# Sheaf edge stage: source-side message sums moved into the shared node-sum PSUM bank, with the per-tile vector adds and their semaphores removed

A Trainium2 kernel in raw Bass, reviewed for correctness before it was run.

## The reference

~~~python
import numpy as np
import jax
import jax.numpy as jnp
def _softmax(x, axis=-1):
    return jax.nn.softmax(x, axis=axis)
def _gelu(x):
    return jax.nn.gelu(x, approximate=True)
def _silu(x):
    return jax.nn.silu(x)
def _sigmoid(x):
    return jax.nn.sigmoid(x)
def _layernorm(x, axis=-1, eps=1e-05):
    m = jnp.mean(x, axis=axis, keepdims=True)
    v = jnp.var(x, axis=axis, keepdims=True)
    return (x - m) / jnp.sqrt(v + eps)
def _scatter_add(tgt, idx, src, axis=0):
    return tgt.at[idx].add(src)
def _segment_sum(src, seg, n):
    return jax.ops.segment_sum(src, seg, n)
kernel_name = 'mk_gnn_resnorm_d4_gnn_r32_336f22'
def setup_inputs(seed: int=0):
    np.random.seed(seed)
    _w = jnp.asarray
    def _rec_inputs():
        import jax
        import jax.numpy as jnp
        _gk = jax.random.key(seed)
        x = -0.0009044 + 1 * jax.random.normal(jax.random.fold_in(_gk, 1), (3125, 16), jnp.float32)
        _s = jax.random.randint(jax.random.fold_in(_gk, 2), (50000,), 0, 3125, jnp.int32)
        _d = jax.random.randint(jax.random.fold_in(_gk, 3), (50000,), 0, 3125, jnp.int32)
        _loop = jnp.arange(3125, dtype=jnp.int32)
        src = jnp.concatenate([_s, _d, _loop])
        dst = jnp.concatenate([_d, _s, _loop])
        _o = jnp.argsort(dst, stable=True)
        src = src[_o]
        dst = dst[_o]
        edge_attr_4 = 0.000714719 + 1.00021 * jax.random.normal(jax.random.fold_in(_gk, 11), (103125, 4), jnp.float32)
        edge_weight1 = jax.random.uniform(jax.random.fold_in(_gk, 13), (103125, 1), jnp.float32, 0.0, 1)
        node_vec1 = jax.random.uniform(jax.random.fold_in(_gk, 14), (3125, 1), jnp.float32, 0.0, 1)
        return (x, src, dst, edge_attr_4, edge_weight1, node_vec1)
    x, src, dst, edge_attr_4, edge_weight1, node_vec1 = _rec_inputs()
    def _L0_gnn_setup():
        import jax, jax.numpy as jnp
        import numpy as np
        N_NODES = 3125
        N_EDGES = 100000
        D_FEAT = 16
        key = jax.random.key(seed)
        kx, ke = jax.random.split(key)
        x = jax.random.normal(kx, (N_NODES, D_FEAT), dtype=jnp.float32)
        edge_index = jax.random.randint(ke, (2, N_EDGES), 0, N_NODES, dtype=jnp.int64)
        return {'x': x, 'edge_index': edge_index}
    _L0_gnn_all = _L0_gnn_setup()
    _L0_gnn_in = {k: v for k, v in _L0_gnn_all.items() if k in ()}
    del _L0_gnn_all
    def _L1_gnn_setup():
        import jax, jax.numpy as jnp
        import numpy as np
        STALK_DIM = 16
        N_NODES = 50000
        N_EDGES = 12500
        HIDDEN = 64
        key = jax.random.key(seed)
        k1, k2, k3, k4 = jax.random.split(key, 4)
        d = STALK_DIM
        x = jax.random.normal(k1, (N_NODES, d), dtype=jnp.float32)
        edge_index = jax.random.randint(k2, (2, N_EDGES), 0, N_NODES, dtype=jnp.int64)
        W1 = jax.random.normal(k3, (HIDDEN, 2 * d), dtype=jnp.float32) * (1.0 / np.sqrt(2 * d))
        b1 = jnp.zeros((HIDDEN,), dtype=jnp.float32)
        W2 = jax.random.normal(k4, (d, HIDDEN), dtype=jnp.float32) * (1.0 / np.sqrt(HIDDEN))
        b2 = jnp.zeros((d,), dtype=jnp.float32)
        return {'x': x, 'edge_index': edge_index, 'W1': W1, 'b1': b1, 'W2': W2, 'b2': b2}
    _L1_gnn_all = _L1_gnn_setup()
    _L1_gnn_in = {k: v for k, v in _L1_gnn_all.items() if k in ('W1', 'b1', 'W2', 'b2')}
    del _L1_gnn_all
    def _L2_gnn_setup():
        import jax, jax.numpy as jnp
        import numpy as np
        N_NODES = 3125
        N_EDGES = 100000
        FEAT = 16
        def gcn_conv(x, src, dst, W, b):
            n = x.shape[0]
            loop = jnp.arange(n, dtype=src.dtype)
            s = jnp.concatenate([src, loop])
            d = jnp.concatenate([dst, loop])
            deg = jax.ops.segment_sum(jnp.ones_like(d, dtype=x.dtype), d, num_segments=n)
            dinv = jnp.where(deg > 0, jax.lax.rsqrt(deg), 0.0)
            norm = dinv[s] * dinv[d]
            h = x @ W
            msg = h[s] * norm[:, None]
            out = jax.ops.segment_sum(msg, d, num_segments=n)
            return out + b
        key = jax.random.key(seed)
        k1, k2, k3, k4 = jax.random.split(key, 4)
        scale = 1.0 / np.sqrt(FEAT)
        return {'x': jax.random.normal(k1, (N_NODES, FEAT), dtype=jnp.float32), 'edge_index': jax.random.randint(k2, (2, N_EDGES), 0, N_NODES, dtype=jnp.int64) if jax.config.jax_enable_x64 else jax.random.randint(k2, (2, N_EDGES), 0, N_NODES, dtype=jnp.int32), 'W1': jax.random.normal(k3, (FEAT, 16), dtype=jnp.float32) * scale, 'b1': jnp.zeros((16,), dtype=jnp.float32), 'W2': jax.random.normal(k4, (16, FEAT), dtype=jnp.float32) * scale, 'b2': jnp.zeros((FEAT,), dtype=jnp.float32)}
    _L2_gnn_all = _L2_gnn_setup()
    _L2_gnn_in = {k: v for k, v in _L2_gnn_all.items() if k in ('W1', 'b1', 'W2', 'b2')}
    del _L2_gnn_all
    def _L3_gnn_setup():
        import jax, jax.numpy as jnp
        import numpy as np
        N, E = (50000, 25000)
        IN_NF, EDGE_NF, HID, OUT_NF, L = (16, 4, 128, 16, 4)
        def _lin(key, fan_in, fan_out):
            kw, kb = jax.random.split(key)
            bound = 1.0 / np.sqrt(fan_in)
            w = jax.random.uniform(kw, (fan_in, fan_out), jnp.float32, -bound, bound)
            b = jax.random.uniform(kb, (fan_out,), jnp.float32, -bound, bound)
            return (w, b)
        key = jax.random.key(seed)
        ks = jax.random.split(key, 16)
        h = jax.random.normal(ks[0], (N, IN_NF), jnp.float32)
        edge_index = jax.random.randint(ks[1], (2, E), 0, N, jnp.int32)
        edge_attr = jax.random.normal(ks[2], (E, EDGE_NF), jnp.float32)
        node_mask = jnp.ones((N, 1), jnp.float32)
        edge_mask = jnp.ones((E, 1), jnp.float32)
        emb_w, emb_b = _lin(ks[3], IN_NF, HID)
        out_w, out_b = _lin(ks[4], HID, OUT_NF)
        e1 = [_lin(jax.random.fold_in(ks[5], i), 2 * HID + EDGE_NF, HID) for i in range(L)]
        e2 = [_lin(jax.random.fold_in(ks[6], i), HID, HID) for i in range(L)]
        n1 = [_lin(jax.random.fold_in(ks[7], i), 2 * HID, HID) for i in range(L)]
        n2 = [_lin(jax.random.fold_in(ks[8], i), HID, HID) for i in range(L)]
        stk = lambda ps, j: jnp.stack([p[j] for p in ps])
        return {'h': h, 'edge_index': edge_index, 'edge_attr': edge_attr, 'node_mask': node_mask, 'edge_mask': edge_mask, 'emb_w': emb_w, 'emb_b': emb_b, 'edge_w1': stk(e1, 0), 'edge_b1': stk(e1, 1), 'edge_w2': stk(e2, 0), 'edge_b2': stk(e2, 1), 'node_w1': stk(n1, 0), 'node_b1': stk(n1, 1), 'node_w2': stk(n2, 0), 'node_b2': stk(n2, 1), 'out_w': out_w, 'out_b': out_b}
    _L3_gnn_all = _L3_gnn_setup()
    _L3_gnn_in = {k: v for k, v in _L3_gnn_all.items() if k in ('emb_w', 'emb_b', 'edge_w1', 'edge_b1', 'edge_w2', 'edge_b2', 'node_w1', 'node_b1', 'node_w2', 'node_b2', 'out_w', 'out_b')}
    del _L3_gnn_all
    return {'x': x, 'src': src, 'dst': dst, 'edge_attr_4': edge_attr_4, 'edge_weight1': edge_weight1, 'node_vec1': node_vec1, 'L1_gnn_W1': _L1_gnn_in['W1'], 'L1_gnn_b1': _L1_gnn_in['b1'], 'L1_gnn_W2': _L1_gnn_in['W2'], 'L1_gnn_b2': _L1_gnn_in['b2'], 'L2_gnn_W1': _L2_gnn_in['W1'], 'L2_gnn_b1': _L2_gnn_in['b1'], 'L2_gnn_W2': _L2_gnn_in['W2'], 'L2_gnn_b2': _L2_gnn_in['b2'], 'L3_gnn_emb_w': _L3_gnn_in['emb_w'], 'L3_gnn_emb_b': _L3_gnn_in['emb_b'], 'L3_gnn_edge_w1': _L3_gnn_in['edge_w1'], 'L3_gnn_edge_b1': _L3_gnn_in['edge_b1'], 'L3_gnn_edge_w2': _L3_gnn_in['edge_w2'], 'L3_gnn_edge_b2': _L3_gnn_in['edge_b2'], 'L3_gnn_node_w1': _L3_gnn_in['node_w1'], 'L3_gnn_node_b1': _L3_gnn_in['node_b1'], 'L3_gnn_node_w2': _L3_gnn_in['node_w2'], 'L3_gnn_node_b2': _L3_gnn_in['node_b2'], 'L3_gnn_out_w': _L3_gnn_in['out_w'], 'L3_gnn_out_b': _L3_gnn_in['out_b']}
def reference(x, src, dst, edge_attr_4, edge_weight1, node_vec1, L1_gnn_W1, L1_gnn_b1, L1_gnn_W2, L1_gnn_b2, L2_gnn_W1, L2_gnn_b1, L2_gnn_W2, L2_gnn_b2, L3_gnn_emb_w, L3_gnn_emb_b, L3_gnn_edge_w1, L3_gnn_edge_b1, L3_gnn_edge_w2, L3_gnn_edge_b2, L3_gnn_node_w1, L3_gnn_node_b1, L3_gnn_node_w2, L3_gnn_node_b2, L3_gnn_out_w, L3_gnn_out_b):
    import jax
    import jax.numpy as jnp
    def _L0_gnn_ref(x, edge_index):
        import jax, jax.numpy as jnp
        import numpy as np
        N_NODES = 3125
        N_EDGES = 100000
        D_FEAT = 16
        row = edge_index[0]
        col = edge_index[1]
        msg = jnp.take(x, col, axis=0)
        tmp = jnp.take(msg, col, axis=0)
        out = jax.ops.segment_sum(tmp, row, num_segments=x.shape[0])
        return out
    def _L1_gnn_ref(x, edge_index, W1, b1, W2, b2):
        import jax, jax.numpy as jnp
        import numpy as np
        STALK_DIM = 16
        N_NODES = 50000
        N_EDGES = 12500
        HIDDEN = 64
        d = x.shape[1]
        n = x.shape[0]
        src, dst = (edge_index[0], edge_index[1])
        xs, xd = (x[src], x[dst])
        def reflection(a, b):
            h = jax.nn.relu(jnp.concatenate([a, b], axis=1) @ W1.T + b1)
            return h @ W2.T + b2
        def householder(v):
            vn = v / jnp.maximum(jnp.linalg.norm(v, axis=1, keepdims=True), 1e-12)
            return jnp.eye(d, dtype=v.dtype)[None] - 2.0 * vn[:, :, None] * vn[:, None, :]
        F_s = householder(reflection(xs, xd))
        F_d = householder(reflection(xd, xs))
        L_sd = -jnp.einsum('eki,ekj->eij', F_s, F_d)
        ones_e = jnp.ones(src.shape[0], dtype=x.dtype)
        deg = jnp.zeros(n, dtype=x.dtype).at[src].add(ones_e).at[dst].add(ones_e)
        deg_inv_sqrt = 1.0 / jnp.sqrt(jnp.maximum(deg, 1e-05))
        coef = deg_inv_sqrt[src] * deg_inv_sqrt[dst]
        msg_s = coef[:, None] * jnp.einsum('eij,ej->ei', L_sd, xd)
        msg_d = coef[:, None] * jnp.einsum('eji,ej->ei', L_sd, xs)
        out = x - jnp.zeros_like(x).at[src].add(msg_s) - jnp.zeros_like(x).at[dst].add(msg_d)
        return jax.nn.relu(out)
    def _L2_gnn_ref(x, edge_index, W1, b1, W2, b2):
        import jax, jax.numpy as jnp
        import numpy as np
        N_NODES = 3125
        N_EDGES = 100000
        FEAT = 16
        def gcn_conv(x, src, dst, W, b):
            n = x.shape[0]
            loop = jnp.arange(n, dtype=src.dtype)
            s = jnp.concatenate([src, loop])
            d = jnp.concatenate([dst, loop])
            deg = jax.ops.segment_sum(jnp.ones_like(d, dtype=x.dtype), d, num_segments=n)
            dinv = jnp.where(deg > 0, jax.lax.rsqrt(deg), 0.0)
            norm = dinv[s] * dinv[d]
            h = x @ W
            msg = h[s] * norm[:, None]
            out = jax.ops.segment_sum(msg, d, num_segments=n)
            return out + b
        src, dst = (edge_index[0], edge_index[1])
        h = gcn_conv(x, src, dst, W1, b1)
        h = jax.nn.relu(h)
        out = gcn_conv(h, src, dst, W2, b2)
        return out
    def _L3_gnn_ref(h, edge_index, edge_attr, node_mask, edge_mask, emb_w, emb_b, edge_w1, edge_b1, edge_w2, edge_b2, node_w1, node_b1, node_w2, node_b2, out_w, out_b):
        import jax, jax.numpy as jnp
        import numpy as np
        N, E = (50000, 25000)
        IN_NF, EDGE_NF, HID, OUT_NF, L = (16, 4, 128, 16, 4)
        def _lin(key, fan_in, fan_out):
            kw, kb = jax.random.split(key)
            bound = 1.0 / np.sqrt(fan_in)
            w = jax.random.uniform(kw, (fan_in, fan_out), jnp.float32, -bound, bound)
            b = jax.random.uniform(kb, (fan_out,), jnp.float32, -bound, bound)
            return (w, b)
        row, col = (edge_index[0], edge_index[1])
        n = h.shape[0]
        h = h @ emb_w + emb_b
        for i in range(L):
            ef = jnp.concatenate([h[row], h[col], edge_attr], axis=1)
            ef = jax.nn.silu(ef @ edge_w1[i] + edge_b1[i])
            ef = jax.nn.silu(ef @ edge_w2[i] + edge_b2[i])
            ef = ef * edge_mask
            agg = jax.ops.segment_sum(ef, row, num_segments=n)
            nf = jnp.concatenate([h, agg], axis=1)
            nf = jax.nn.silu(nf @ node_w1[i] + node_b1[i])
            nf = nf @ node_w2[i] + node_b2[i]
            h = (h + nf) * node_mask
        out = (h @ out_w + out_b) * node_mask
        return out
    edge_index = jnp.stack([src, dst])
    x = _layernorm(x + _L0_gnn_ref(x, edge_index), axis=-1)
    x = _layernorm(x + _L1_gnn_ref(x, edge_index, L1_gnn_W1, L1_gnn_b1, L1_gnn_W2, L1_gnn_b2), axis=-1)
    x = _layernorm(x + _L2_gnn_ref(x, edge_index, L2_gnn_W1, L2_gnn_b1, L2_gnn_W2, L2_gnn_b2), axis=-1)
    x = _layernorm(x + _L3_gnn_ref(x, edge_index, edge_attr_4, node_vec1, edge_weight1, L3_gnn_emb_w, L3_gnn_emb_b, L3_gnn_edge_w1, L3_gnn_edge_b1, L3_gnn_edge_w2, L3_gnn_edge_b2, L3_gnn_node_w1, L3_gnn_node_b1, L3_gnn_node_w2, L3_gnn_node_b2, L3_gnn_out_w, L3_gnn_out_b), axis=-1)
    return x
_drawn_inputs = setup_inputs
def setup_inputs(seed=0):
    import zlib
    import numpy as np
    out = dict(_drawn_inputs(seed))
    spreads = {'L1_gnn_b1': (0.0, 0.701),
     'L1_gnn_b2': (0.0, 0.506),
     'L2_gnn_b1': (0.0, 0.1),
     'L2_gnn_b2': (0.0, 0.1)}
    factors = {'edge_attr_4': 8.0,
     'edge_weight1': 8.0,
     'L3_gnn_edge_b1': 8.0,
     'L3_gnn_edge_b2': 3.019,
     'L3_gnn_node_b1': 8.0,
     'L3_gnn_node_b2': 2.903,
     'L3_gnn_out_b': 6.313}
    for name, (base, spread) in spreads.items():
        noise = np.random.default_rng([zlib.crc32(name.encode()), seed]).standard_normal(out[name].shape)
        drawn = base * np.exp(spread * noise) if base else spread * noise
        out[name] = jnp.asarray(drawn.astype(out[name].dtype))
    for name, factor in factors.items():
        out[name] = (out[name] * factor).astype(out[name].dtype)
    return out
~~~

## The kernel before

This version passed the check below.

Parts that the change does not touch are left out, as marked.

~~~python
import math
from contextlib import ExitStack
import numpy as np
import concourse.bass as bass
from concourse import mybir
F32 = mybir.dt.float32
BF16 = mybir.dt.bfloat16
I32 = mybir.dt.int32
ALU = mybir.AluOpType
ACT = mybir.ActivationFunctionType
AX = mybir.AxisListType.X
P = 128
N = 3125
E = 103125
F = 16
HID = 128
LAYERS = 4
EA = 4
R1 = 64
BN = 125
BLOCKS = N // BN
COLS = -(-E // P)
LASTROW = E - (P - 1) * COLS
SUBS = 2
TILE = SUBS * P
GROUP = 4
NS = GROUP * SUBS
TURNS = -(-((E + BLOCKS * (TILE - 1)) // TILE) // GROUP)
TILES = TURNS * GROUP
NSUB = TILES * SUBS
ROWC = NSUB + 1
PADSRC = 4000
SC_HALF = 13
SC_TURNS = COLS // (2 * SC_HALF)
W_DST, W_REL, W_VALID, W_EW, W_ATTR, W_DLO, W_DHI, PW = 0, 1, 2, 3, 4, 8, 9, 10
AP9 = 9 * EA
T1W = 2 * R1 + F + 1
EPS_LN = 1e-5
# ... lines 39 to 57 left out
def layer_norm(nc, link, out, x, sq, st):
# ... lines 59 to 68 left out
    link(nc.vector.tensor_tensor(out, out, m.unsqueeze(2).to_broadcast(wide), ALU.mult))
def gather_half(nc, gp, m, i, h, idx, rows, table, gathered, rows_used, idx_ready, tiles_before=0, halves_before=0):
    half = NS // 2
    for used in rows_used:
        gp.wait_ge(used, tiles_before + (i * GROUP + (2 * h + 2)))
    gp.sem_inc(m.pool_steps, 1)
    nc.gpsimd.tensor_copy(idx[:, h * half:(h + 1) * half],
                          m.meta[:, bass.ds(i * NS + h * half, half), W_DST].bitcast(I32)).then_inc(idx_ready, 1)
    gp.wait_ge(idx_ready, halves_before + (i * 2 + (h + 1)))
    gp.sem_inc(m.pool_steps, 1)
    for u in (2 * h, 2 * h + 1):
        for s in range(u * SUBS, (u + 1) * SUBS):
            gp.indirect_dma_start(rows[:, s, :], None, table,
                                  bass.IndirectOffsetOnAxis(ap=idx[:, s:s + 1], axis=0)).then_inc(gathered[u], 16)
def one_hots(nc, m, rec, src=None, dst_low=None, dst_high=None):
    for s in range(SUBS):
# ... lines 85 to 93 left out
    return last
def flat(ap):
    return ap.rearrange("p o f -> p (o f)")
def block_of(eng, m, i, u):
    return eng.value_load(m.tile_block[0:1, bass.ds(i * GROUP + u, 1)], min_val=0, max_val=BLOCKS - 1)
class Mem:
# ... lines 100 to 104 left out
def sb(nc, ctx, name, shape, dt=F32):
    return ctx.enter_context(nc.sbuf_tensor(f"{ctx.name}_{name}", shape, dt))
def bank(nc, ctx, name):
    return ctx.enter_context(nc.psum_tensor(f"{ctx.name}_{name}", [P, 512], F32))
def sems(nc, ctx, names):
    own = [ctx.enter_context(nc.semaphore(f"{ctx.name}_{n}")) for n in names.split()]
# ... lines 111 to 117 left out
def pool_dma_sems(nc, ctx, names):
    return tuple(nc.alloc_semaphore(f"{ctx.name}_{n}") for n in names.split())
def sort_edges(nc, m, src, dst, edge_attr, edge_w):
    NBK = BLOCKS + 1
    with Stage("sort_edges") as ctx:
# ... lines 123 to 154 left out
        def _(sp):
# ... lines 156 to 168 left out
            for w in range(PW):
                sp.dma_start(m.slots.rearrange("(p c) w -> p (c w)", p=P)[:, w * ROWC:(w + 1) * ROWC],
                             zero_src).then_inc(zeroed, 16)
            sp.wait_ge(scat0, 16 * SC_HALF * SC_TURNS)
            sp.wait_ge(scat1, 16 * SC_HALF * SC_TURNS)
# ... lines 174 to 176 left out
        def _(gp):
# ... lines 178 to 190 left out
            nc.gpsimd.affine_select(out=m.row_masks[:, :], in_=m.row_masks[:, :], compare_op=ALU.is_ge, fill=0.0,
                                    base=3 * EA - 1, pattern=[[3 * EA, 3]],
                                    channel_multiplier=-1).then_inc(const_ready, 1)
            gp.wait_ge(zeroed, 16 * PW)
            with gp.Fori(0, SC_TURNS) as i:
                for h in range(2):
# ... lines 197 to 208 left out
        def _(act):
# ... lines 210 to 214 left out
            with act.Fori(1, SC_TURNS) as i:
                for h in range(2):
                    act.wait_ge(scattered[h], i * (16 * SC_HALF))
                    c = i * (2 * SC_HALF) + h * SC_HALF
                    nc.scalar.copy(rec_buf[:, h, :, :], rec[:, bass.ds(c, SC_HALF), :])
                    nc.scalar.copy(row_buf[:, h, :], row[:, bass.ds(c, SC_HALF)]).then_inc(copied, 1)
        @block.vector
        def _(dve):
# ... lines 223 to 294 left out
def first_pass(nc, m, x, dst):
    with Stage("first_pass") as ctx:
# ... lines 297 to 324 left out
        def _(sp):
            sp.dma_start(yidx[:, :], dst[0:N].rearrange("(p b) -> p b", p=BN)).then_inc(yidx_in, 16)
            sp.dma_start(m.x[:, :, :], x.rearrange("(b p) f -> p b f", p=BN)).then_inc(m.x_in, 16)
            sp.wait_ge(y_in, 16 * BLOCKS)
            sp.wait_ge(ones_set, 1)
# ... lines 330 to 343 left out
        def _(gp):
            gp.wait_ge(yidx_in, 16)
            gp.wait_ge(ones_set, 1)
            for b in range(BLOCKS):
                gp.indirect_dma_start(ynode[:, b, 0:F], None, x,
                                      bass.IndirectOffsetOnAxis(ap=yidx[:, b:b + 1], axis=0)).then_inc(y_in, 16)
            gp.wait_ge(y_out, 16)
            with gp.Fori(0, TURNS) as i:
# ... lines 352 to 354 left out
        def _(dve):
# ... lines 356 to 373 left out
            def build(i, u):
                dve.wait_ge(summed, i * GROUP + (u + 1))
                tile = slice(u * SUBS, (u + 1) * SUBS)
                one_hots(nc, m, rec[:, tile, :], oh[:, tile, :], dlo[:, tile, :], dhi[:, tile, :]).then_inc(tile_ready, 1)
            def add(i, u):
                blk = block_of(dve, m, i, u)
                dve.wait_ge(summed, i * GROUP + (u + 1 + GROUP))
                acc = flat(m.acc[:, bass.ds(blk, 1), :])
                nc.vector.tensor_tensor(acc, acc, psY[u % 2][0:BN, 0:F + 1], ALU.add).then_inc(added, 1)
                dve.wait_ge(added, i * GROUP + (u + 1 + 2))
            def turn(i, before):
                records(i)
                build(i, 0)
# ... lines 387 to 405 left out
        def _(pe):
# ... lines 407 to 411 left out
            with pe.Fori(0, TURNS) as i:
                pe.wait_ge(attr_ready, i + 1)
                for u in range(GROUP):
                    pe.wait_ge(tile_ready, i * GROUP + (u + 1))
                    pe.wait_ge(copied, i * GROUP + (u + 1))
                    for s in range(SUBS):
# ... lines 418 to 426 left out
                    pe.wait_ge(gathered[u], i * 32 + 32)
                    pe.wait_ge(added, i * GROUP + (u + 1))
                    for s in range(SUBS):
                        last = nc.tensor.matmul(psY[u % 2][0:BN, 0:F + 1], oh[:, u * SUBS + s, :],
                                                yg[:, u * SUBS + s, :], start=(s == 0), stop=(s == SUBS - 1))
                    last.then_inc(summed, 1)
            nc.tensor.matmul(psD[0:BN, 0:BLOCKS], zero[:, 0:BN], zero[:, 0:BLOCKS], start=False, stop=True,
                             skip_group_check=True).then_inc(deg_done, 1)
        @block.scalar
        def _(act):
# ... lines 437 to 464 left out
def nodes_before_l1(nc, m, w):
    with Stage("nodes_before_l1") as ctx:
# ... lines 467 to 473 left out
        to_dst = sb(nc, ctx, "rows_of_dst", [BN, BLOCKS, T1W])
        pT = [bank(nc, ctx, f"xT_psum{k}") for k in range(2)]
        pW = [bank(nc, ctx, f"project_psum{k}") for k in range(2)]
        (var_ready, root_ready, step, w_zero, w_in, bd_zero, bd_in, b2_in, x_ready, transposed, copied, projected, drained,
         deg_ready, deg_root, tab_ready, tab_out) = sems(
            nc, ctx, "var_ready root_ready norm_step w_zero w_in bd_zero bd_in b2_in x_ready xT_psum_ready xT_ready "
            "projected drained deg_ready deg_root table_ready table_out")
        block = ctx.enter_context(nc.Block())
        @block.sync
        def _(sp):
            sp.wait_ge(w_zero, 1)
            w1, b1, w2, b2 = w["L1_gnn_W1"], w["L1_gnn_b1"], w["L1_gnn_W2"], w["L1_gnn_b2"]
            with nc.allow_non_contiguous_dma(reason="a small weight, transposed"):
                for k, part in enumerate((0, 1, 1, 0)):
                    sp.dma_start(w1_sb[0:F, k, :], w1[:, part * F:(part + 1) * F].rearrange("h f -> f h")).then_inc(w_in, 16)
                for k in (0, 3):
# ... lines 490 to 505 left out
        def _(dve):
            link = Links(dve, step)
            dve.wait_ge(m.x_in, 16)
            link(nc.vector.tensor_tensor(m.x[:, :, :], m.x[:, :, :], m.acc[:, :, 0:F], ALU.add))
            norm_steps(nc, dve, link, m, m.x[:, :, :], sq[:, :, :], st, var_ready, root_ready)
            link(nc.vector.memset(xo[:, :, :], 1.0))
            nc.vector.tensor_copy(xo[:, :, 0:F], m.x[:, :, :]).then_inc(x_ready, 1)
            link(nc.vector.tensor_tensor(deg[:, :], m.acc[:, :, F], m.deg_dst[:, :], ALU.add))
            nc.vector.tensor_scalar(deg[:, :], deg[:, :], 1e-5, None, ALU.max).then_inc(deg_ready, 1)
            dve.wait_ge(deg_root, 1)
# ... lines 516 to 549 left out
                                 w1_sb[:, :, :].rearrange("p k h -> p (k h)"), start=True, stop=True).then_inc(projected, 1)
def sheaf_edges(nc, m):
    PAIR = [P, NS, 2, F]
    with Stage("sheaf_edges") as ctx:
        idx = sb(nc, ctx, "index_buf", [P, NS], I32)
        rows = sb(nc, ctx, "rows_gathered", [P, NS, T1W])
        ohT = sb(nc, ctx, "one_hot_chunk", [BN, GROUP * TILE], BF16)
        rec = sb(nc, ctx, "turn_records", [P, NS, PW])
        hid = sb(nc, ctx, "hidden", [P, 2, TILE])
        xs = sb(nc, ctx, "x_src_dst", [P, NS, 2, F + 1])
        vu = sb(nc, ctx, "reflectors", [P, NS, 2, F])
        w = sb(nc, ctx, "reflected_once", [P, NS, 2, F])
        msg = sb(nc, ctx, "messages", [P, NS, 2, F])
        msg_src = sb(nc, ctx, "messages_to_src", [P, NS, F])
        prod = sb(nc, ctx, "products", [P, NS, 2, F])
        dots = sb(nc, ctx, "dots", [P, NS, 2])
        rcp = sb(nc, ctx, "two_over_norm", [P, NS, 2])
        coef = sb(nc, ctx, "coefficients", [P, NS])
        low = sb(nc, ctx, "dst_low", [P, NS])
        dist = sb(nc, ctx, "distance", [P, NS, BN])
        oh = sb(nc, ctx, "one_hot_src", [P, NS, BN])
        dlo = sb(nc, ctx, "one_hot_dst_low", [P, NS, BN])
        dhi = sb(nc, ctx, "one_hot_dst_high", [P, NS, BLOCKS])
        wide = sb(nc, ctx, "messages_by_block", [P, NS, BLOCKS, F])
        zero = sb(nc, ctx, "zero_square", [P, BLOCKS * F], BF16)
        psZ = [bank(nc, ctx, f"hidden_psum{k}") for k in range(2)]
        psV, psX = bank(nc, ctx, "reflector_psum"), bank(nc, ctx, "x_src_psum")
        psS = [bank(nc, ctx, f"src_sum_psum{k}") for k in range(2)]
        psD = bank(nc, ctx, "dst_sum_psum")
        (idx_ready, chunk0, chunk1, z_done, z_ready, hid_ready, hid_used, turn_psum, turn_in, x_in,
         math_done, math_step, tile_ready, summed, added, zeroed, d_done,
         act_step, low_ready, gates) = sems(
            nc, ctx, "idx_ready chunk_in0 chunk_in1 z_done z_ready hid_ready hid_used turn_psum "
            "turn_in x_dst_in math_done math_step tile_ready summed added zeroed d_done act_step low_ready gates")
        gathered = pool_dma_sems(nc, ctx, "gathered0 gathered1 gathered2 gathered3")
        chunk_in = (chunk0, chunk1)
        block = ctx.enter_context(nc.Block())
        @block.sync
        def _(sp):
            load_chunks(nc, sp, m, ohT, chunk_in, z_done)
        @block.gpsimd
        def _(gp):
            with gp.Fori(0, TURNS) as i:
                for h in range(2):
                    gather_half(nc, gp, m, i, h, idx, rows, m.tab1, gathered, (z_done, x_in), idx_ready)
        @block.tensor
        def _(pe):
            pe.sem_inc(z_done, GROUP)
            pe.sem_inc(hid_used, 2)
            pe.sem_inc(summed, GROUP)
            pe.wait_ge(zeroed, 2)
            nc.tensor.matmul(psD[0:BN, 0:BLOCKS * F], zero[:, 0:BN], zero[:, :], start=True, stop=False,
                             skip_group_check=True)
            def hidden(i, u):
                blk = block_of(pe, m, i, u)
                pe.wait_ge(hid_ready, i * GROUP + (u + 1))
                cols = slice(u * TILE, (u + 1) * TILE)
                if u % 2 == 0:
                    pe.wait_ge(chunk_in[u // 2], i * 16 + 16)
                for k in range(3):
                    nc.tensor.matmul(psZ[u % 2][:, 0:TILE], flat(m.rows1[:, bass.ds(blk, 1), k, 0:2 * R1]),
                                     ohT[:, cols], start=(k == 0), stop=False, skip_group_check=True)
                pe.wait_ge(gathered[u], i * 32 + 32)
                for s in range(SUBS):
                    last = nc.tensor.matmul(psZ[u % 2][:, s * P:(s + 1) * P], rows[:, u * SUBS + s, 0:2 * R1],
                                            m.ident[:, :], start=False, stop=(s == SUBS - 1), is_transpose=True,
                                            skip_group_check=True)
                last.then_inc(z_ready, 1)
                for s in range(u * SUBS, (u + 1) * SUBS):
                    for k in range(3):
                        last = nc.tensor.matmul(psX[:, s * (F + 1):(s + 1) * (F + 1)], ohT[:, s * P:(s + 1) * P],
                                                flat(m.rows1[:, bass.ds(blk, 1), k, 2 * R1:T1W]),
                                                start=(k == 0), stop=(k == 2))
                last.then_inc(z_done, 1)
            def reflectors(i, u):
                pe.wait_ge(hid_ready, i * GROUP + (u + 1 + 2))
                for s in range(SUBS):
                    out = psV[:, (u * SUBS + s) * 2 * F:(u * SUBS + s + 1) * 2 * F]
                    nc.tensor.matmul(out, m.ones3[:, :], m.b2_parts[:, 0:2 * F], start=True, stop=False)
                    last = nc.tensor.matmul(out, hid[:, u % 2, s * P:(s + 1) * P], m.w2_pair[:, :], start=False, stop=True)
                last.then_inc(hid_used, 1)
            def sums(i, u):
                pe.wait_ge(tile_ready, i * GROUP + (u + 1))
                pe.wait_ge(low_ready, i * GROUP + (u + 1))
                pe.wait_ge(added, i * GROUP + (u + 1))
                for s in range(u * SUBS, (u + 1) * SUBS):
                    nc.tensor.matmul(psS[u % 2][0:BN, 0:F], oh[:, s, :], msg_src[:, s, :],
                                     start=(s % SUBS == 0), stop=(s % SUBS == SUBS - 1))
                    last = nc.tensor.matmul(psD[0:BN, 0:BLOCKS * F], dlo[:, s, :],
                                            wide[:, s, :, :].rearrange("p b f -> p (b f)"),
                                            start=False, stop=False, skip_group_check=True)
                last.then_inc(summed, 1)
            def turn(i, summing):
                pe.wait_ge(turn_in, i + 1)
                for u in range(GROUP):
                    hidden(i, u)
                    if summing is not None:
                        sums(summing, u)
                    if u:
                        reflectors(i, u - 1)
                reflectors(i, GROUP - 1)
            turn(0, None)
            turn(1, None)
            with pe.Fori(2, TURNS) as i:
                turn(i, i - 2)
            for i in (TURNS - 2, TURNS - 1):
                for u in range(GROUP):
                    sums(i, u)
            nc.tensor.matmul(psD[0:BN, 0:BLOCKS * F], zero[:, 0:BN], zero[:, :], start=False, stop=True,
                             skip_group_check=True).then_inc(d_done, 1)
        @block.scalar
        def _(act):
            act.sem_inc(hid_ready, 2)
            act.sem_inc(x_in, GROUP)
            act.sem_inc(turn_in, 1)
            def lows(i):
                nc.scalar.copy(low[:, :], m.meta[:, i * NS:(i + 1) * NS, W_DLO] if isinstance(i, int)
                               else m.meta[:, bass.ds(i * NS, NS), W_DLO]).then_inc(act_step, 1)
                act.wait_ge(act_step, i * (1 + GROUP) + 1)
            def one_hot_low(i, u):
                tile = slice(u * SUBS, (u + 1) * SUBS)
                for s in range(u * SUBS, (u + 1) * SUBS):
                    last = nc.scalar.activation(dist[:, s, :], m.iota[:, 0:BN], ACT.Abs, bias=low[:, s:s + 1], scale=-1.0)
                last.then_inc(act_step, 1)
                act.wait_ge(act_step, i * (1 + GROUP) + (u + 2))
                act.wait_ge(summed, i * GROUP + (u + 1))
                nc.scalar.activation(dlo[:, tile, :], dist[:, tile, :], ACT.Relu, bias=1.0, scale=-1.0).then_inc(low_ready, 1)
            def turn(i, before):
                if before is not None:
                    lows(before)
                for u in range(GROUP):
                    act.wait_ge(z_ready, i * GROUP + (u + 1))
                    act.wait_ge(hid_used, i * GROUP + (u + 1))
                    nc.scalar.activation(hid[:, u % 2, :], psZ[u % 2][:, 0:TILE], ACT.Relu).then_inc(hid_ready, 1)
                    if before is not None:
                        one_hot_low(before, u)
                act.wait_ge(math_done, i + 1)
                for u in range(GROUP):
                    act.wait_ge(gathered[u], i * 32 + 32)
                    tile = slice(u * SUBS, (u + 1) * SUBS)
                    nc.scalar.copy(xs[:, tile, 1, :], rows[:, tile, 2 * R1:T1W]).then_inc(x_in, 1)
                act.wait_ge(hid_used, i * GROUP + (GROUP + 2))
                act.wait_ge(z_done, i * GROUP + (GROUP + GROUP))
                nc.scalar.copy(xs[:, :, 0, :], psX[:, 0:NS * (F + 1)].rearrange("p (s f) -> p s f", s=NS))
                nc.scalar.copy(vu[:, :, :, :], psV[:, 0:NS * 2 * F].rearrange("p (s q f) -> p s q f", s=NS, q=2))\
                    .then_inc(turn_in, 1)
            turn(0, None)
            with act.Fori(1, TURNS) as i:
                turn(i, i - 1)
            lows(TURNS - 1)
            for u in range(GROUP):
                one_hot_low(TURNS - 1, u)
        @block.vector
        def _(dve):
            link = Links(dve, math_step)
            link(nc.vector.memset(zero[:, :], 0.0))
            link(nc.vector.memset(m.acc[:, :, :], 0.0))
            dve.sem_inc(zeroed, 2)
            dve.sem_inc(added, 2)
            dve.sem_inc(math_done, 1)
            PER, first = 17, link.n
            tt, V = nc.vector.tensor_tensor, nc.vector
            def spread(a):
                return a.unsqueeze(3).to_broadcast(PAIR)
            def reflect(i):
                dve.wait_ge(turn_in, i + 2)
                link(tt(prod[:, :, :, :], vu[:, :, :, :], vu[:, :, :, :], ALU.mult))
                link(V.tensor_reduce(rcp[:, :, :], prod[:, :, :, :], AX, ALU.add))
                link(V.tensor_scalar(rcp[:, :, :], rcp[:, :, :], 1e-24, 0.5, ALU.max, ALU.mult))
                link(V.reciprocal(rcp[:, :, :], rcp[:, :, :]))
                yield
                link(tt(prod[:, :, :, :], vu[:, :, :, :], xs[:, :, :, 0:F], ALU.mult))
                link(V.tensor_reduce(dots[:, :, :], prod[:, :, :, :], AX, ALU.add))
                link(tt(dots[:, :, :], dots[:, :, :], rcp[:, :, :], ALU.mult))
                link(tt(prod[:, :, :, :], vu[:, :, :, :], spread(dots[:, :, :]), ALU.mult))
                yield
                for q in range(2):
                    last = tt(w[:, :, 1 - q, :], xs[:, :, q, 0:F], prod[:, :, q, :], ALU.subtract)
                link(last)
                link(tt(prod[:, :, :, :], vu[:, :, :, :], w[:, :, :, :], ALU.mult))
                link(V.tensor_reduce(dots[:, :, :], prod[:, :, :, :], AX, ALU.add))
                link(tt(dots[:, :, :], dots[:, :, :], rcp[:, :, :], ALU.mult))
                yield
                link(tt(prod[:, :, :, :], vu[:, :, :, :], spread(dots[:, :, :]), ALU.mult))
                tt(coef[:, :], xs[:, :, 0, F], xs[:, :, 1, F], ALU.mult)
                link(tt(w[:, :, :, :], w[:, :, :, :], prod[:, :, :, :], ALU.subtract))
                link(tt(msg[:, :, :, :], w[:, :, :, :],
                        coef[:, :].unsqueeze(2).unsqueeze(3).to_broadcast(PAIR), ALU.mult))
                dve.sem_inc(math_done, 1)
                link(V.tensor_copy(rec[:, :, :], m.meta[:, i * NS:(i + 1) * NS, :] if isinstance(i, int)
                                   else m.meta[:, bass.ds(i * NS, NS), :]))
                link(tt(dhi[:, :, :], m.iota[:, 0:BLOCKS].unsqueeze(1).to_broadcast([P, NS, BLOCKS]),
                        rec[:, :, W_DHI].unsqueeze(2).to_broadcast([P, NS, BLOCKS]), ALU.is_equal))
                yield
            def build(i, u):
                dve.wait_ge(summed, i * GROUP + (u + 1))
                tile = slice(u * SUBS, (u + 1) * SUBS)
                one_hots(nc, m, rec[:, tile, :], oh[:, tile, :])
                nc.vector.tensor_copy(msg_src[:, tile, :], msg[:, tile, 0, :])
                for s in range(u * SUBS, (u + 1) * SUBS):
                    last = tt(wide[:, s, :, :], dhi[:, s, :].unsqueeze(2).to_broadcast([P, BLOCKS, F]),
                              msg[:, s, 1, :].unsqueeze(1).to_broadcast([P, BLOCKS, F]), ALU.mult)
                last.then_inc(tile_ready, 1)
            def add(i, u):
                blk = block_of(dve, m, i, u)
                dve.wait_ge(summed, i * GROUP + (u + 1 + GROUP))
                acc = flat(m.acc[:, bass.ds(blk, 1), 0:F])
                nc.vector.tensor_tensor(acc, acc, psS[u % 2][0:BN, 0:F], ALU.add).then_inc(added, 1)
                dve.wait_ge(added, i * GROUP + (u + 1 + 2))
            def turn(i, before):
                link.base, link.n = i * PER + first, 0
                for u, _ in enumerate(reflect(i)):
                    if before is not None:
                        add(before, u)
                for u in range(GROUP):
                    build(i, u)
                assert link.n == PER, link.n
            turn(0, None)
            dve.sem_inc(gates, 1)
            with dve.Fori(1, TURNS) as i:
                turn(i, i - 1)
            for u in range(GROUP):
                add(TURNS - 1, u)
            link.base, link.n = first + PER * TURNS, 0
            dve.wait_ge(d_done, 1)
            link(nc.vector.tensor_tensor(m.acc[:, :, 0:F], m.acc[:, :, 0:F],
                                         psD[0:BN, 0:BLOCKS * F].rearrange("p (b f) -> p b f", b=BLOCKS), ALU.add))
def load_chunks(nc, sp, m, ohT, chunk_in, used, atT=None):
    with sp.Fori(0, TURNS) as i:
        for h in range(2):
            sp.wait_ge(used, i * GROUP + (2 * h + 2))
            cols = slice(h * 2 * TILE, (h + 1) * 2 * TILE)
            sp.dma_start(ohT[:, cols], m.ohT[bass.ds(i, 1), :, cols].rearrange("o p c -> (o p) c")).then_inc(chunk_in[h], 16)
            if atT is not None:
                sp.dma_start(atT[:, cols],
                             m.atT[bass.ds(i, 1), :, cols].rearrange("o p c -> (o p) c")).then_inc(chunk_in[h], 16)
def residual_norm(nc, m, name, add, relu=False):
    with Stage(name) as ctx:
        sq = sb(nc, ctx, "squares", [BN, BLOCKS, F])
        st = sb(nc, ctx, "row_stats", [BN, 3, BLOCKS])
        var_ready, root_ready, step = sems(nc, ctx, "var_ready root_ready norm_step")
        block = ctx.enter_context(nc.Block())
        @block.vector
        def _(dve):
            link = Links(dve, step)
            if relu:
                link(nc.vector.tensor_tensor(sq[:, :, :], m.x[:, :, :], add[:, :, 0:F], ALU.add))
                link(nc.vector.tensor_scalar(sq[:, :, :], sq[:, :, :], 0.0, None, ALU.max))
                link(nc.vector.tensor_tensor(m.x[:, :, :], m.x[:, :, :], sq[:, :, :], ALU.add))
            else:
                link(nc.vector.tensor_tensor(m.x[:, :, :], m.x[:, :, :], add[:, :, 0:F], ALU.add))
            norm_steps(nc, dve, link, m, m.x[:, :, :], sq[:, :, :], st, var_ready, root_ready)
        @block.scalar
        def _(act):
            root(nc, act, st[:, 2, :], var_ready, root_ready)
def conv_nodes_in(nc, m, name, w_dram, x_in):
    with Stage(name) as ctx:
        wt = sb(nc, ctx, "weight", [F, F])
        xT = sb(nc, ctx, "xT", [F, N])
        rest = sb(nc, ctx, "rest", [BN, BLOCKS, F])
        pT = [bank(nc, ctx, f"xT_psum{k}") for k in range(2)]
        pW = bank(nc, ctx, "project_psum")
        w_in, deg_ready, deg_root, transposed, copied, projected, step = sems(
            nc, ctx, "w_in deg_ready deg_root xT_psum_ready xT_ready projected step")
        block = ctx.enter_context(nc.Block())
# ... lines 815 to 818 left out
        def _(pe):
            transpose_nodes(nc, pe, m, x_in, F, pT, xT, transposed, copied)
            pe.wait_ge(w_in, 16)
            pe.wait_ge(copied, -(-BLOCKS // 4))
# ... lines 823 to 841 left out
def conv_edges(nc, m, name, b_dram, out, last_conv):
    with Stage(name) as ctx:
# ... lines 844 to 850 left out
        bias = sb(nc, ctx, "bias", [BN, F])
        psG = [bank(nc, ctx, f"row_psum{k}") for k in range(2)]
        psD = bank(nc, ctx, "sum_psum")
        (b_in, chunk0, chunk1, low_step, hot_ready, fetched, spread_done, summed, zeroed, d_done, step) = sems(
            nc, ctx, "b_in chunk_in0 chunk_in1 low_step hot_ready fetched spread_done summed zeroed d_done step")
        chunk_in = (chunk0, chunk1)
        block = ctx.enter_context(nc.Block())
        @block.sync
# ... lines 859 to 862 left out
        def _(gp):
            with gp.Fori(0, TURNS) as i:
                for h in range(2):
                    gp.wait_ge(summed, i * GROUP + (2 * h + 2))
                    gp.sem_inc(m.pool_steps, 1)
                    half = slice(h * NS // 2, (h + 1) * NS // 2)
                    nc.gpsimd.tensor_copy(low[:, half], m.meta[:, bass.ds(i * NS + h * (NS // 2), NS // 2), W_DLO])\
                        .then_inc(low_step, 1)
                    gp.wait_ge(low_step, i * 2 + (h + 1))
# ... lines 872 to 877 left out
        def _(pe):
            pe.sem_inc(fetched, GROUP)
            pe.sem_inc(summed, GROUP)
            pe.wait_ge(zeroed, 1)
            nc.tensor.matmul(psD[0:BN, 0:BLOCKS * F], zero[:, 0:BN], zero[:, :], start=True, stop=False,
                             skip_group_check=True)
            def fetch(i, u):
                blk = block_of(pe, m, i, u)
                pe.wait_ge(spread_done, i * GROUP + (u + 1))
                if u % 2 == 0:
                    pe.wait_ge(chunk_in[u // 2], i * 16 + 16)
                for s in range(SUBS):
                    for k in range(3):
                        c = (u * SUBS + s) * P
                        last = nc.tensor.matmul(psG[u % 2][:, s * F:(s + 1) * F], ohT[:, c:c + P],
                                                flat(m.rows2[:, bass.ds(blk, 1), k, :]), start=(k == 0), stop=(k == 2))
                last.then_inc(fetched, 1)
            def sums(i, u):
                pe.wait_ge(spread_done, i * GROUP + (u + 1 + 2))
                pe.wait_ge(hot_ready, i * GROUP + (u + 1))
                for s in range(SUBS):
                    last = nc.tensor.matmul(psD[0:BN, 0:BLOCKS * F], dlo[:, u * SUBS + s, :],
                                            wide[:, u * SUBS + s, :, :].rearrange("p b f -> p (b f)"),
                                            start=False, stop=False, skip_group_check=True)
                last.then_inc(summed, 1)
            for u in range(GROUP):
# ... lines 904 to 911 left out
            nc.tensor.matmul(psD[0:BN, 0:BLOCKS * F], zero[:, 0:BN], zero[:, :], start=False, stop=True,
                             skip_group_check=True).then_inc(d_done, 1)
        @block.vector
        def _(dve):
            link = Links(dve, step)
            nc.vector.memset(zero[:, :], 0.0).then_inc(zeroed, 1)
            dve.sem_inc(spread_done, 2)
            with dve.Fori(0, TURNS) as i:
# ... lines 920 to 932 left out
            link.base, link.n = 2 * TURNS, 0
            dve.wait_ge(d_done, 1)
            dve.wait_ge(b_in, 16)
            full = [BN, BLOCKS, F]
# ... lines 937 to 942 left out
CHUNK = 500
CHUNKS = [(c, min(CHUNK, N - c)) for c in range(0, N, CHUNK)]
# ... lines 945 to 975 left out
def egnn_layers(nc, m, w):
    W_DMAS = 8 + 9 + 3
    with Stage("egnn") as ctx:
# ... lines 979 to 1010 left out
        NC = len(CHUNKS)
        def before(i, u, lag):
            return (i, u - lag) if u >= lag else (i - 1, u - lag + GROUP)
        def pipeline(eng, steps):
# ... lines 1015 to 1028 left out
        def _(sp):
            with sp.Fori(0, LAYERS) as l:
# ... lines 1031 to 1048 left out
                with sp.Fori(0, TURNS) as i:
                    for h in range(2):
                        sp.wait_ge(z_done, l * TILES + i * GROUP + (2 * h + 2))
                        cols = slice(h * 2 * TILE, (h + 1) * 2 * TILE)
                        sp.dma_start(ohT[:, cols], m.ohT[bass.ds(i, 1), :, cols].rearrange("o p c -> (o p) c"))\
# ... lines 1054 to 1066 left out
        def _(pe):
# ... lines 1068 to 1070 left out
            with pe.Fori(0, LAYERS) as l:
# ... lines 1072 to 1085 left out
                def hidden(i, u):
                    t = l * TILES + i * GROUP
                    blk = block_of(pe, m, i, u)
                    pe.wait_ge(hid_ready, t + (u + 1))
                    cols = slice(u * TILE, (u + 1) * TILE)
                    if u % 2 == 0:
# ... lines 1092 to 1098 left out
                    for s in range(SUBS):
                        last = nc.tensor.matmul(psZ[u % 2][:, s * P:(s + 1) * P], q_got[:, u * SUBS + s, :], m.ident[:, :],
                                                start=False, stop=(s == SUBS - 1), is_transpose=True, skip_group_check=True)
                    last.then_inc(z_done, 1)
                def features(i, u):
                    t = l * TILES + i * GROUP
                    pe.wait_ge(ef_ready, t + (u + 1))
                    pe.wait_ge(hid_ready, t + (u + 1 + 2))
                    for s in range(SUBS):
                        out = psY[u % 2][:, s * HID:(s + 1) * HID]
                        nc.tensor.matmul(out, m.ones3[:, :], m.b2_parts[:, :], start=True, stop=False)
                        last = nc.tensor.matmul(out, hid[:, u % 2, s * P:(s + 1) * P], w_2[:, :], start=False, stop=True)
                    last.then_inc(hid_used, 1)
                def sums(i, u):
                    t = l * TILES + i * GROUP
                    pe.wait_ge(added, t + (u + 1))
                    pe.wait_ge(hot_ready, t + (u + 1))
                    pe.wait_ge(ef_ready, t + (u + 1 + 2))
# ... lines 1117 to 1133 left out
        def _(act):
# ... lines 1135 to 1138 left out
            with act.Fori(0, LAYERS) as l:
# ... lines 1140 to 1144 left out
                def hidden(i, u):
                    t = l * TILES + i * GROUP
                    act.wait_ge(z_done, t + (u + 1 + GROUP))
                    act.wait_ge(hid_used, t + (u + 1))
                    nc.scalar.activation(hid[:, u % 2, :], psZ[u % 2][:, 0:TILE], ACT.Silu, bias=biases[:, 0:1])\
                        .then_inc(hid_ready, 1)
                def features(i, u):
                    t = l * TILES + i * GROUP
                    act.wait_ge(hid_used, t + (u + 1 + 2))
                    act.wait_ge(summed, t + (u + 1))
                    nc.scalar.activation(ef[:, u % 2, :, :].rearrange("p s h -> p (s h)"), psY[u % 2][:, 0:SUBS * HID],
# ... lines 1156 to 1164 left out
        def _(dve):
# ... lines 1166 to 1169 left out
            LAYER_STEPS = 14 + 4 * BLOCKS + NC + TURNS
            with dve.Fori(0, LAYERS) as l:
# ... lines 1172 to 1196 left out
                def add(i, u):
# ... lines 1198 to 1200 left out
                    to = agg[:, bass.ds(blk * BN, BN)]
                    nc.vector.tensor_tensor(to, to, psS[u % 2][:, 0:BN], ALU.add).then_inc(added, 1)
                    dve.wait_ge(added, t + (u + 1 + 2))
                pipeline(dve, (build, add))
                dve.sem_inc(edges_done, 1)
# ... lines 1206 to 1256 left out
def program(nc, t, out):
    m = Mem()
    with Stage("kept") as ctx:
# ... lines 1260 to 1270 left out
        m.x_in = ctx.enter_context(nc.semaphore("x_in"))
# ... lines 1272 to 1282 left out
        m.tab3 = nc.dram_tensor("egnn_table_of_dst", (N, HID), F32).ap()
        m.tab1 = nc.dram_tensor("sheaf_table_of_dst", (N, T1W), F32).ap()
        m.pool_steps = ctx.enter_context(nc.semaphore("pool_steps"))
        m.slots = nc.dram_tensor("slot_table", (P * ROWC, PW), F32).ap()
        m.ytab = nc.dram_tensor("y_table", (N, F + 1), F32).ap()
        m.ohT = nc.dram_tensor("one_hot_src_T", (TURNS, BN, GROUP * TILE), BF16).ap()
        m.atT = nc.dram_tensor("attr_parts_T", (TURNS, AP9, GROUP * TILE), BF16).ap()
# ... lines 1290 to 1302 left out
def kernel(**inputs):
# ... lines 1304 to 1307 left out
    for name, a in inputs.items():
        a = np.ascontiguousarray(a)
        arrays["in_" + name] = a
        t[name] = nc.dram_tensor("in_" + name, a.shape, mybir.dt.from_np(a.dtype), kind="ExternalInput").ap()
    out = nc.dram_tensor("out_x", (N, F), F32, kind="ExternalOutput").ap()
# ... lines 1313 to 1315 left out
~~~

## The change

The stage sums each edge's two messages onto its source and destination nodes. Both sums now accumulate in one PSUM bank, `psD`: the source matmul writes the 16 columns of its tile's block, picked by a block number loaded on the tensor engine, and the destination matmul still covers all 400 columns. This drops the two `psS` banks, the `add` step on the vector engine with its `added` handshake, and the zeroing of `m.acc`. The accumulated bank is copied once into `m.acc` at the end, and `reflect` becomes a plain function.

~~~diff
--- before.py
+++ after.py
@@ -573,15 +573,13 @@
         wide = sb(nc, ctx, "messages_by_block", [P, NS, BLOCKS, F])
         zero = sb(nc, ctx, "zero_square", [P, BLOCKS * F], BF16)
         psZ = [bank(nc, ctx, f"hidden_psum{k}") for k in range(2)]
         psV, psX = bank(nc, ctx, "reflector_psum"), bank(nc, ctx, "x_src_psum")
-        psS = [bank(nc, ctx, f"src_sum_psum{k}") for k in range(2)]
-        psD = bank(nc, ctx, "dst_sum_psum")
-        (idx_ready, chunk0, chunk1, z_done, z_ready, hid_ready, hid_used, turn_psum, turn_in, x_in,
-         math_done, math_step, tile_ready, summed, added, zeroed, d_done,
-         act_step, low_ready, gates) = sems(
-            nc, ctx, "idx_ready chunk_in0 chunk_in1 z_done z_ready hid_ready hid_used turn_psum "
-            "turn_in x_dst_in math_done math_step tile_ready summed added zeroed d_done act_step low_ready gates")
+        psD = bank(nc, ctx, "node_sum_psum")
+        (idx_ready, chunk0, chunk1, z_done, z_ready, hid_ready, hid_used, turn_in, x_in,
+         math_done, math_step, tile_ready, summed, zeroed, d_done, act_step, low_ready) = sems(
+            nc, ctx, "idx_ready chunk_in0 chunk_in1 z_done z_ready hid_ready hid_used "
+            "turn_in x_dst_in math_done math_step tile_ready summed zeroed d_done act_step low_ready")
         gathered = pool_dma_sems(nc, ctx, "gathered0 gathered1 gathered2 gathered3")
         chunk_in = (chunk0, chunk1)
         block = ctx.enter_context(nc.Block())
         @block.sync
@@ -596,9 +594,10 @@
         def _(pe):
             pe.sem_inc(z_done, GROUP)
             pe.sem_inc(hid_used, 2)
             pe.sem_inc(summed, GROUP)
-            pe.wait_ge(zeroed, 2)
+            pe.wait_ge(zeroed, 1)
+            by_block = psD[0:BN, 0:BLOCKS * F].rearrange("p (b f) -> p b f", b=BLOCKS)
             nc.tensor.matmul(psD[0:BN, 0:BLOCKS * F], zero[:, 0:BN], zero[:, :], start=True, stop=False,
                              skip_group_check=True)
             def hidden(i, u):
                 blk = block_of(pe, m, i, u)
@@ -628,14 +627,14 @@
                     nc.tensor.matmul(out, m.ones3[:, :], m.b2_parts[:, 0:2 * F], start=True, stop=False)
                     last = nc.tensor.matmul(out, hid[:, u % 2, s * P:(s + 1) * P], m.w2_pair[:, :], start=False, stop=True)
                 last.then_inc(hid_used, 1)
             def sums(i, u):
+                blk = block_of(pe, m, i, u)
                 pe.wait_ge(tile_ready, i * GROUP + (u + 1))
                 pe.wait_ge(low_ready, i * GROUP + (u + 1))
-                pe.wait_ge(added, i * GROUP + (u + 1))
                 for s in range(u * SUBS, (u + 1) * SUBS):
-                    nc.tensor.matmul(psS[u % 2][0:BN, 0:F], oh[:, s, :], msg_src[:, s, :],
-                                     start=(s % SUBS == 0), stop=(s % SUBS == SUBS - 1))
+                    nc.tensor.matmul(flat(by_block[:, bass.ds(blk, 1), :]), oh[:, s, :], msg_src[:, s, :],
+                                     start=False, stop=False, skip_group_check=True)
                     last = nc.tensor.matmul(psD[0:BN, 0:BLOCKS * F], dlo[:, s, :],
                                             wide[:, s, :, :].rearrange("p b f -> p (b f)"),
                                             start=False, stop=False, skip_group_check=True)
                 last.then_inc(summed, 1)
@@ -702,11 +701,9 @@
         @block.vector
         def _(dve):
             link = Links(dve, math_step)
             link(nc.vector.memset(zero[:, :], 0.0))
-            link(nc.vector.memset(m.acc[:, :, :], 0.0))
-            dve.sem_inc(zeroed, 2)
-            dve.sem_inc(added, 2)
+            dve.sem_inc(zeroed, 1)
             dve.sem_inc(math_done, 1)
             PER, first = 17, link.n
             tt, V = nc.vector.tensor_tensor, nc.vector
             def spread(a):
@@ -716,21 +713,18 @@
                 link(tt(prod[:, :, :, :], vu[:, :, :, :], vu[:, :, :, :], ALU.mult))
                 link(V.tensor_reduce(rcp[:, :, :], prod[:, :, :, :], AX, ALU.add))
                 link(V.tensor_scalar(rcp[:, :, :], rcp[:, :, :], 1e-24, 0.5, ALU.max, ALU.mult))
                 link(V.reciprocal(rcp[:, :, :], rcp[:, :, :]))
-                yield
                 link(tt(prod[:, :, :, :], vu[:, :, :, :], xs[:, :, :, 0:F], ALU.mult))
                 link(V.tensor_reduce(dots[:, :, :], prod[:, :, :, :], AX, ALU.add))
                 link(tt(dots[:, :, :], dots[:, :, :], rcp[:, :, :], ALU.mult))
                 link(tt(prod[:, :, :, :], vu[:, :, :, :], spread(dots[:, :, :]), ALU.mult))
-                yield
                 for q in range(2):
                     last = tt(w[:, :, 1 - q, :], xs[:, :, q, 0:F], prod[:, :, q, :], ALU.subtract)
                 link(last)
                 link(tt(prod[:, :, :, :], vu[:, :, :, :], w[:, :, :, :], ALU.mult))
                 link(V.tensor_reduce(dots[:, :, :], prod[:, :, :, :], AX, ALU.add))
                 link(tt(dots[:, :, :], dots[:, :, :], rcp[:, :, :], ALU.mult))
-                yield
                 link(tt(prod[:, :, :, :], vu[:, :, :, :], spread(dots[:, :, :]), ALU.mult))
                 tt(coef[:, :], xs[:, :, 0, F], xs[:, :, 1, F], ALU.mult)
                 link(tt(w[:, :, :, :], w[:, :, :, :], prod[:, :, :, :], ALU.subtract))
                 link(tt(msg[:, :, :, :], w[:, :, :, :],
@@ -739,9 +733,8 @@
                 link(V.tensor_copy(rec[:, :, :], m.meta[:, i * NS:(i + 1) * NS, :] if isinstance(i, int)
                                    else m.meta[:, bass.ds(i * NS, NS), :]))
                 link(tt(dhi[:, :, :], m.iota[:, 0:BLOCKS].unsqueeze(1).to_broadcast([P, NS, BLOCKS]),
                         rec[:, :, W_DHI].unsqueeze(2).to_broadcast([P, NS, BLOCKS]), ALU.is_equal))
-                yield
             def build(i, u):
                 dve.wait_ge(summed, i * GROUP + (u + 1))
                 tile = slice(u * SUBS, (u + 1) * SUBS)
                 one_hots(nc, m, rec[:, tile, :], oh[:, tile, :])
@@ -749,32 +742,21 @@
                 for s in range(u * SUBS, (u + 1) * SUBS):
                     last = tt(wide[:, s, :, :], dhi[:, s, :].unsqueeze(2).to_broadcast([P, BLOCKS, F]),
                               msg[:, s, 1, :].unsqueeze(1).to_broadcast([P, BLOCKS, F]), ALU.mult)
                 last.then_inc(tile_ready, 1)
-            def add(i, u):
-                blk = block_of(dve, m, i, u)
-                dve.wait_ge(summed, i * GROUP + (u + 1 + GROUP))
-                acc = flat(m.acc[:, bass.ds(blk, 1), 0:F])
-                nc.vector.tensor_tensor(acc, acc, psS[u % 2][0:BN, 0:F], ALU.add).then_inc(added, 1)
-                dve.wait_ge(added, i * GROUP + (u + 1 + 2))
-            def turn(i, before):
+            def turn(i):
                 link.base, link.n = i * PER + first, 0
-                for u, _ in enumerate(reflect(i)):
-                    if before is not None:
-                        add(before, u)
+                reflect(i)
                 for u in range(GROUP):
                     build(i, u)
                 assert link.n == PER, link.n
-            turn(0, None)
-            dve.sem_inc(gates, 1)
+            turn(0)
             with dve.Fori(1, TURNS) as i:
-                turn(i, i - 1)
-            for u in range(GROUP):
-                add(TURNS - 1, u)
+                turn(i)
             link.base, link.n = first + PER * TURNS, 0
             dve.wait_ge(d_done, 1)
-            link(nc.vector.tensor_tensor(m.acc[:, :, 0:F], m.acc[:, :, 0:F],
-                                         psD[0:BN, 0:BLOCKS * F].rearrange("p (b f) -> p b f", b=BLOCKS), ALU.add))
+            link(nc.vector.tensor_copy(m.acc[:, :, 0:F],
+                                       psD[0:BN, 0:BLOCKS * F].rearrange("p (b f) -> p b f", b=BLOCKS)))
 def load_chunks(nc, sp, m, ohT, chunk_in, used, atT=None):
     with sp.Fori(0, TURNS) as i:
         for h in range(2):
             sp.wait_ge(used, i * GROUP + (2 * h + 2))
~~~

## The check

The check is the build for the chip, then a run in the instruction-level simulator with its race detector on. The run must end, and the outputs must be finite and agree with the reference within bounds. The ways it can end:

A. it passes
B. a data race: two accesses to the same memory (SBUF, PSUM or DRAM) that nothing orders, a PSUM bank conflict among them
C. a semaphore race: a wait that different increments can meet, or an increment or clear that is not ordered with a wait and can change what the wait sees
D. deadlock or hang: instructions wait on each other for ever, whether the build finds the cycle, the simulator stops, or the run times out
E. NaN or inf turns up in an output or on the way
F. wrong values: finite, but they differ from the reference by more than the check allows
G. a read of memory that was never written or still holds another tile's data, or an access out of bounds
H. the build refuses the kernel: no space, an operand or instruction that the hardware rules do not allow, or a check of the builder such as low-precision accumulation
I. the chip stops the program with an error

## The review, before the run

**Matmul output at a register-held PSUM offset (least trusted).** `flat(by_block[:, bass.ds(blk, 1), :])` is the only new kind of operand.
- `by_block` is [125, 25, 16] over `psD[0:BN, 0:400]`. The slice starts at column 16·blk and flattens to [125, 16], matching `oh[:, s, :]` (128×125) and `msg_src[:, s, :]` (128×16).
- `block_of` bounds blk to 0..24, so the last column is 399. That stays inside one 512-column bank.
- The start partition stays 0. Dynamic slices of an AP followed by a rearrange already occur in `load_chunks`, and dynamic matmul inputs in `hidden`.
- No shown line uses a dynamic matmul output, so a builder refusal remains possible.

**Register use.** PE now makes 8 block loads per loop trip instead of 4, plus 8 in the tail. Each value is used immediately by two matmuls, and `hidden` already needs more addresses per load. The index `(i-2)*GROUP+u` starts at 0 in `Fori(2, TURNS)`, and the tail passes plain ints.

**Accumulation bits.** The opening zero matmul with `start=True` covers 125×400, so every written-bit the later matmuls meet is set. Both matmuls in `sums` use `start=False`, so each adds. The Trainium skill's PSUM page warns that a second `first_mm` in a bank clears the bits of an open group. The old source matmul had `start=(s % SUBS == 0)`, but the new one does not. No other tensor shares this bank.

**Who touches `psD`.** Only PE does until `d_done`, which the last PE matmul increments. DVE waits `d_done >= 1` before its copy, so there is no cross-engine overlap.

**Dropping the `m.acc` memset.** The final `tensor_copy` overwrites all of `m.acc[:, :, 0:F]`. Column F keeps the earlier degree instead of zero. The `residual_norm` code reads only `0:F`, and the degree was consumed in `nodes_before_l1`.

**Reuse of matmul inputs.** `summed` starts at 4, and `sums(i-1,u)` brings it to 4i+u+1.
- `build(i,u)` waits exactly that before rewriting `oh`, `msg_src` and `wide`.
- `one_hot_low` waits the same before rewriting `dlo`. Neither relied on `added`.

**`msg`, `rec`, `dhi` across turns.** DVE alone reads and writes them, in program order with links. For tile 3, the old code already rewrote all three (links 15–17) before `add(before, 3)`. The removed waits were therefore not what protected them.

**Counts.**
- `reflect` has 4+4+4+5 = 17 links, matching `PER`. All four `yield` lines are gone, so the call executes rather than creating an idle generator.
- `first` becomes 1, and the bases follow from it.
- `zeroed` is incremented once and waited at 1, after the linked memset.
- The semaphore tuple and the name string both hold 17 entries in the same order. `turn_psum`, `gates` and `added` have no remaining use in the stage.

**Deadlock.** The change only removes waits. For turn 1, DVE `build(1,0)` needs `sums(0,0)`, which runs in PE turn 2. PE turn 2 needs `turn_in >= 3`, which ACT turn 1 supplies after `math_done >= 2` from `reflect(0)`. No cycle exists. TURNS is 107, and PE drains turns 105 and 106 in the tail.

**Unawaited last increments.** No engine now waits for the last four `summed` counts. The last `x_in` and `math_done` counts were already unawaited in the passing version, and the later PE `d_done` covers the work.

**Numerics.** Operands are fp32 and PSUM accumulates in fp32. The old form added PSUM tile sums into fp32 SBUF, so only the summation order changes. The sign and the b, f layout are unchanged.

Chances: A 83%, B 3%, C 1%, D 1%, E 1%, F 3%, G 1%, H 6%, I 1%.
Forecast: A.

## The result

The version passed the check.

## Which parts matter

Each of these was run through the same check:

- the change without its part at lines 577 to 583 (from `psS = [bank(nc, ctx, f"src_sum_psum{k}") for k in range(2)]`) of the kernel before: passed the check

## Why

**One bank, two running sums.** The opening matmul writes `psD[0:BN, 0:BLOCKS * F]` with `start=True`. It covers 125 partitions and 400 columns, so the written-bits of every later output are set. Both matmuls in `sums` then use `start=False`, so each adds. They run on one engine in program order.

The easy slip was to keep `start=(s % SUBS == 0)` on the source matmul. It would clear the bank's bits and set only its own 16 columns again. The next destination matmul would then overwrite the other 384 columns and lose their sums. Not run.

**The block offset.** `block_of` is bounded to 0..24, so the output starts at column 16·blk and ends at column 399 at most. TURNS is 107, so there are 428 tiles. `hidden` on the tensor engine already loaded the block number of every one of them. The final copy reads the bank as `"p (b f) -> p b f"`, which is the layout the offset assumes. The pass shows that the builder takes a register-held offset on a matmul output.

**The removed waits.** The old `add(i - 1, u)` waited for `summed` at 4(i−1)+u+5 = 4i+u+1. `build(i, u)` still waits for exactly that before it rewrites `oh`, `msg_src` and `wide`. `one_hot_low(i, u)` waits for the same count before it rewrites `dlo`. The earlier `reflect(i)` rewrites `msg`, `rec` and `dhi`, which the tensor engine never reads. The PE wait on `added` protected only the reuse of `psS`, and `psS` now has no user.

**Reading the bank.** The vector engine touches `psD` only after `dve.wait_ge(d_done, 1)`. The last PE matmul makes that increment, so the missing wait for the last four `summed` counts leaves no PSUM access unordered.

**`m.acc` without its memset.** The end is now a `tensor_copy` over `m.acc[:, :, 0:F]`, so old contents cannot enter the sum. Dropping the memset but keeping the add would have mixed in the first pass's sums. Not run. Column F keeps its old value. `residual_norm` reads only `0:F`, and the pass is the evidence for readers in lines left out.

**Counts.** `zeroed` is raised by 1 and awaited at 1. Leaving the wait at 2 would have hung the tensor engine. Not run. `first = link.n` follows the dropped memset by itself. With all four `yield` lines gone, `reflect(i)` runs when called. A single one left behind would have made it an unused generator with `link.n` at 0, and `assert link.n == PER` would have stopped the build. Not run.

**The run with a part left out.** With lines 577 to 583 kept as before, the check passed too. The two spare banks and the names `added`, `gates` and `turn_psum` are therefore inert. Removing them is cleanup, and the correctness of the rest does not hang on freeing those banks.

**Not settled.** No run isolates the accumulate flags, the dropped memset or the removed waits. That `link` waits for its instruction, so that `zeroed` follows the memset of `zero`, lies in lines left out. Only the passes of the versions before and after the change support it.

## On a chip

The pass leaves open how the chip handles a matmul whose PSUM output offset is held in a register, since nothing shown ran one there. By the code the offset is a multiple of 64 bytes inside one bank. The Trainium skill's page on PSUM says that matmul writes land in issue order and that `first_mm` acts on the whole bank over the quadrants written, which agrees with one opening `start=True` matmul.

## The review in hindsight

The forecast was right. The deciding step was to see that "The opening zero matmul with `start=True` covers 125×400" and that both later matmuls add, while the old source matmul still carried a `start` flag. The second was to check that the waits kept in `build` and `one_hot_low` were enough without `added`.

The main doubt, a builder refusal of a dynamic matmul output, was a fair one, because no shown line had that form. The pass closed it.

The removed vector-engine waits needed two arguments, and the review gave both. The old `add(i - 1, u)` and the kept `build(i, u)` wait for the same count, 4i+u+1, which covers `oh`, `msg_src` and `wide`. `msg`, `rec` and `dhi` are rewritten before that wait, and there the review's point that the vector engine alone uses them is the one that holds for every tile; the remark on tile 3 supports it.

## What to carry to other kernels

When two sums that are open together are moved into the same quadrants of one PSUM bank, check that only one matmul opens the bank there, that it reaches every quadrant used later, and that no later matmul there carries a start flag until both sums have had their last matmul. By the Trainium skill's page on PSUM, a second one makes the other group's next matmul overwrite its partial sum, with no error raised. When a handshake is removed, name each buffer it protected and show that this buffer is gone or that a kept wait, drain or barrier covers the same work before the buffer is reused. When a zeroing is removed, check that the final write replaces what was there and does not add to it.
